# A change to a kernel

A Trainium2 kernel in raw Bass. Each change is traced through the code before it is run; then its result is given, and at the end why.

## The inputs

From the reference program:

~~~python
kernel_name = 'mk_gnn_preln_d2_gnn_r8_310ea3'
~~~

The reference program's inputs, by name, type and shape:

~~~text
x: float32 [6250, 64]
src: int32 [206250]
dst: int32 [206250]
L0_gnn_W1: float32 [64, 128]
L0_gnn_b1: float32 [128]
L0_gnn_W2: float32 [128, 128]
L0_gnn_b2: float32 [128]
L0_gnn_W3: float32 [128, 128]
L0_gnn_b3: float32 [128]
L0_gnn_W4: float32 [128, 64]
L0_gnn_b4: float32 [64]
L1_gnn_WM1: float32 [64, 128]
L1_gnn_bM1: float32 [128]
L1_gnn_WM2: float32 [128, 128]
L1_gnn_bM2: float32 [128]
L1_gnn_WM3: float32 [128, 64]
L1_gnn_bM3: float32 [64]
L1_gnn_WU1: float32 [128, 128]
L1_gnn_bU1: float32 [128]
L1_gnn_WU2: float32 [128, 128]
L1_gnn_bU2: float32 [128]
L1_gnn_WU3: float32 [128, 64]
L1_gnn_bU3: float32 [64]
~~~

## The kernel

This version passes the check below. Parts that the changes do not touch are left out, as marked.

~~~python
import numpy as np
import concourse.bass as bass
from concourse import mybir
from contextlib import ExitStack
FP32 = mybir.dt.float32
BF16 = mybir.dt.bfloat16
I32 = mybir.dt.int32
I16 = mybir.dt.int16
FP32R = mybir.dt.float32r
FP16 = mybir.dt.float16
U16 = mybir.dt.uint16
U8 = mybir.dt.uint8
# ... lines 13 to 16 left out
P = 128
N = 6250
E = 206250
F = 64
H = 128
# ... lines 22 to 31 stand in the diff
FXP = 3 * FT
TAG = 8192
SMALLEST = 2.0 ** -9
FP16_OF_BF16_ONE = 1.875
GROUP = 32
GROUPS = P // GROUP
HOT_RING = 5
CNT_RING = 3
# ... lines 40 to 42 left out
A_RING = 2
STEP = 4
SPANS = [(0, 2), (2, 6), (6, 10), (10, 14), (14, 18)] + [(w, min(w + 2 * STEP, NW)) for w in range(18, NW, 2 * STEP)]
PIECE = 7
# ... lines 47 to 54 stand in the diff
    def sb(self, name, shape, dt=FP32):
        return self.ctx.enter_context(self.nc.sbuf_tensor(f"{self.tag}_{name}", shape, dt))
    def ps(self, name, shape, dt=FP32):
        return self.ctx.enter_context(self.nc.psum_tensor(f"{self.tag}_{name}", shape, dt))
    def sem(self, name):
        return self.sems.enter_context(self.nc.semaphore(f"{self.tag}_{name}"))
# ... lines 61 to 64 left out
def group_of(u):
    return max(g for g, first in enumerate(FIRST_PAIR) if first <= u)
# ... lines 67 to 71 left out
    if u == 0:
        return range(16 * k, 16 * k + 16)
    return range(20 * k - 12 * (k > SHORT), 20 * k + 20 - 12 * (k >= SHORT))
# ... lines 75 to 84 stand in the diff
    with Phase(nc, "build", sems) as ph:
        sb = ph.sb
        h64 = sums[:, :, 0:F]
        xin = xres[:, :, :]
        parts_pad = sb("parts_pad", [P, NW, FXP], BF16)
        parts66 = parts_pad[:, :, :].rearrange("p w (t f) -> p w t f", f=FT)
        parts64 = parts66[:, :, :, 1:F + 1]
# ... lines 92 to 120 stand in the diff
        tile_no = sb("tile_no", [P, 2 * STEP, RUN], I16)
        scaled = sb("scaled", [P, 2 * STEP, RUN])
        keys_t = sb("keys_t", [P, KEY_RING, 2, P, 2], BF16)
        pairs = [sb(f"cnts{i}", [P, 2, NW, P // 2], U16) for i in range(A_RING)]
# ... lines 125 to 127 left out
        hot_lo = [sb(f"hot_lo{i}", [P, GROUP, P], BF16) for i in range(HOT_RING)]
        hot_a = [sb(f"hot_a{i}", [P, P, NA], FP16) for i in range(2)]
        tmp = pairs[A_RING - 1][:, :, :, :].rearrange("p t w f -> p (t w f)").bitcast(FP32).rearrange("p (w f) -> p w f", f=F)
        ps_cnt = [ph.ps(f"ps_cnt{i}", [P, 2, 512]) for i in range(CNT_RING)]
# ... lines 132 to 151 stand in the diff
        keys_copied = ph.sem("keys_copied")
        hot_ready = ph.sem("hot_ready")
        first_turned = ph.sem("first_keys_turned")
# ... lines 155 to 163 left out
        shares = [slice(NW * i // 4, NW * (i + 1) // 4) for i in range(4)]
        def wide(row, w):
            return stats[:, row, w, None].broadcast_to([P, w.stop - w.start, F])
        def both(u):
            return min(2, NW - 2 * u)
        sevenths = [slice(q * PIECE, (q + 1) * PIECE) for q in range(PIECES)]
        def left_over(q):
            return ps_out[q % 2][:, :, :].rearrange("p t f -> p (t f)")[:, 0:PIECE * F].rearrange("p (w f) -> p w f", f=F)
        with nc.Block() as block:
# ... lines 173 to 179 stand in the diff
                    for i in range(PIECES):
                        sp.dma_start(dram["counts"][i, :, 2 * u:2 * u + both(u), :],
                                     pairs[u % A_RING][:, 0:both(u), i * PIECE:(i + 1) * PIECE, :].bitcast(U8).rearrange("p w c d -> p w (c d)")
                                     ).then_inc(stored[u % A_RING], 16)
                for i in range(A_RING):
                    sp.wait_ge(stored[i], 16 * PIECES * len(range(i, NU, A_RING)))
# ... lines 186 to 230 stand in the diff
                done = [0]
                def link(ins):
# ... lines 233 to 268 stand in the diff
                    dve.wait_ge(edges_in[g], 16 * n)
                    src, dst = edges[:, lo:hi, :, 0], edges[:, lo:hi, :, 1]
                    link(v.tensor_scalar(tile_no[:, 0:n, :], src, 7, None, ALU.logical_shift_right))
                    v.scalar_tensor_tensor(keys[:, 0, lo:hi, :], tile_no[:, 0:n, :], float(-P), src, ALU.mult, ALU.add)
                    link(v.scalar_tensor_tensor(scaled[:, 0:n, :], dst, 64.0, tile_no[:, 0:n, :], ALU.mult, ALU.add))
                    v.tensor_tensor(keys[:, 1, lo:hi, :], scaled[:, 0:n, :],
                                    node64[:, lo:hi, None].broadcast_to([P, n, RUN]), ALU.subtract).then_inc(keyed, 1)
                def match(hot, grid, k, width, u, c, n):
                    shape = [P, n, width // 2, 2]
                    return v.tensor_tensor(hot.rearrange("p c (k t) -> p c k t", t=2),
                                           grid[:, :].rearrange("p (k t) -> p k t", t=2)[:, None, :, :].broadcast_to(shape),
                                           keys_t[:, u % KEY_RING, k, c:c + n, None, :].broadcast_to(shape), ALU.is_equal)
                def chunk_hots(u, c, n):
                    if c == 0:
                        dve.wait_ge(keys_copied, u + 1)
                        if u >= 2:
                            dve.wait_ge(counted, base(u - 1))
                    match(hot_a[u % 2][:, c:c + n, :], grid_a, 1, NA, u, c, n)
                def lane_hots(u, q):
                    s = u * GROUPS + q
                    if s >= HOT_RING:
                        dve.wait_ge(counted, counted_with(s - HOT_RING))
                    match(hot_lo[s % HOT_RING][:, :, :], grid_lo, 0, P, u, GROUP * q, GROUP).then_inc(hot_ready, 1)
                def total_pair(u):
                    n = both(u)
                    dve.wait_ge(summed_out, 2 * u + n)
                    v.tensor_reduce(sums[:, 2 * u:2 * u + n, :],
                                    ps_out[u % 2][:, 0:n, 0:3 * FX].rearrange("p w (t f) -> p w f t", t=3), AX.X,
                                    ALU.add).then_inc(totalled, 1)
                def norm_total(q):
                    v.tensor_reduce(stats[:, 0, shares[q]], xin[:, shares[q], :], AX.X, ALU.add).then_inc(summed, 1)
                def norm_mean(q):
                    dve.wait_ge(summed, q + 1)
                    v.tensor_scalar(stats[:, 1, shares[q]], stats[:, 0, shares[q]], 1.0 / F, None, ALU.mult).then_inc(averaged, 1)
                def norm_centre(q):
                    dve.wait_ge(averaged, q + 1)
                    v.tensor_tensor(h64[:, shares[q], :], xin[:, shares[q], :], wide(1, shares[q]),
                                    ALU.subtract).then_inc(centred, 1)
                def norm_squares(q):
                    dve.wait_ge(squared, q + 1)
                    v.tensor_reduce(stats[:, 2, shares[q]], tmp[:, shares[q], :], AX.X, ALU.add).then_inc(squares_summed, 1)
                def norm_invert():
                    dve.wait_ge(rooted, 1)
                    link(v.reciprocal(stats[:, 4, :], stats[:, 3, :]))
                def norm_scale(q):
# ... lines 314 to 345 stand in the diff
                for u in range(1, NU):
                    if u > 1:
                        chunk_hots(u, 0, P)
                    for q in range(GROUPS):
                        if u == 1:
                            chunk_hots(u, GROUP * q, GROUP)
                        lane_hots(u, q)
                        if q == 0 and u >= 3:
                            total_pair(u - 3)
# ... lines 355 to 362 stand in the diff
                v.tensor_copy(seen_sums[:, 0:NW:2, :], sums[:, 0:NW:2, 0:1])
                link(v.tensor_copy(seen_sums[:, 1:NW:2, :], sums[:, 1:NW:2, F:FX]))
            @block.scalar
            def _(act):
                def copy_keys(u, b):
# ... lines 368 to 370 left out
                    nc.scalar.activation(keys_t[:, u % KEY_RING, :, :, :], ps_key[b % CNT_RING][:, :, :, None].broadcast_to([P, 2, P, 2]),
                                         ACT.Identity).then_inc(keys_copied, 1)
                def copy_counts(u, k):
# ... lines 374 to 379 left out
                    act.wait_ge(counted, b + 1)
                    n = both(u)
                    d = nodes_of(u, k)
# ... lines 383 to 396 stand in the diff
                                         ACT.Identity).then_inc(keys_copied, 1)
                def copy_first(lo, hi):
                    for k in range(lo, hi):
# ... lines 400 to 403 left out
                def round1(q):
                    act.wait_ge(rest, q + 1)
                    nc.scalar.activation(parts64[:, sevenths[q], 1, 0:F], left_over(q), ACT.Identity).then_inc(part1, 1)
# ... lines 407 to 420 stand in the diff
                round0(0)
                round0(1)
                round0(2)
                round1(0)
# ... lines 425 to 431 stand in the diff
                round1(2)
                round0(5)
                round1(3)
                round2(2)
                round2(3)
                round0(6)
# ... lines 438 to 444 stand in the diff
                round2(5)
                round1(6)
                round2(6)
                copy_first(6, steps(0))
                for u in range(1, NU):
                    for k in range(steps(u)):
# ... lines 451 to 460 stand in the diff
                    pe.wait_ge(keyed, group_of(u) + 1)
                    for k in range(2):
                        last = nc.tensor.transpose(to[:, k, :], keys[:, k, 2 * u:2 * u + 2, :].rearrange("p w e -> p (w e)"),
                                                   ident_b[:, :])
                    return last
                def count(u, k):
                    b = base(u) + k
                    d = nodes_of(u, k)
                    if b >= CNT_RING:
                        pe.wait_ge(copied, b - CNT_RING + 1)
                    if b in (2, 6):
                        pe.wait_ge(keys_copied, 1 if b == 2 else 3)
                    if k == SHORT and 0 < u < NU - 2:
                        turn_keys(u + 2, ps_key[b % CNT_RING])
                    for odd in range(2):
                        kind = (BF16, FP16)[odd]
                        for j, c in enumerate(d[odd::2]):
# ... lines 478 to 480 left out
                            for t in range(both(u)):
                                e = slice(t * RUN, (t + 1) * RUN)
                                last = nc.tensor.matmul(ps_cnt[b % CNT_RING][:, t, j * NW:(j + 1) * NW],
# ... lines 484 to 486 left out
                    last.then_inc(counted, 1)
                def use(u, lo, hi):
                    for t in range(lo, hi):
                        w, c = 2 * u + t // (NW + 1), t % (NW + 1)
                        to = ps_out[u % 2][:, w % 2, 0:3 * FX].rearrange("p (t f) -> p t f", f=FX)
                        with_check = slice(w % 2, w % 2 + FX)
# ... lines 493 to 499 left out
                        if c < NW:
                            last = nc.tensor.matmul(to, cnts[u % A_RING][:, w % 2, c, :],
                                                    parts66[:, c, :, with_check], start=(c == 0), stop=False)
                        else:
                            last = nc.tensor.matmul(to, small_b[:, :], parts66[:, w, :, with_check],
# ... lines 505 to 519 stand in the diff
                        pe.wait_ge(part2, q - 1)
                    nc.tensor.matmul(left_over(q), ident[:, :], h64[:, sevenths[q], :], start=True, stop=False)
                    nc.tensor.matmul(left_over(q), minus_b[:, :], parts64[:, sevenths[q], 0, 0:F], start=False, stop=True).then_inc(rest, 1)
                def take_second(q):
                    pe.wait_ge(part1, q + 1)
                    nc.tensor.matmul(left_over(q), minus_b[:, :], parts64[:, sevenths[q], 1, 0:F], start=False, stop=True,
                                     skip_group_check=True).then_inc(rest2, 1)
                def count_first(lo, hi):
                    for k in range(lo, hi):
# ... lines 529 to 562 left out
    for engine in pattern:
# ... lines 564 to 567 left out
WIDE_RING = 3
# ... lines 569 to 577 left out
def place(step, b):
# ... lines 579 to 582 left out
    if b == BLOCKS - 1:
        first = {"w3": 0, "w4": 1, "tx": 2, "th": 5, "m1": 7, "m2": 8, "m3": 9, "ty": 10}
    elif b == BLOCKS - 2:
        first = {"w3": 1, "w4": 2, "tx": 3, "th": 8, "m1": 10, "m2": 11, "m3": 12, "ty": 13}
    else:
        first = {"w3": 1, "w4": 2, "tx": 3, "th": 6, "m1": 8, "m2": 9, "m3": 10, "ty": 13}
# ... lines 589 to 598 left out
def net(nc, sems, dram, xres, sums, hT, keys, seen_sums, ident, W, Bc, left, out):
    with Phase(nc, "net", sems) as ph:
        sb = ph.sb
        first = sb("first", [P, NW, 2 * H], FP32R)
# ... lines 603 to 621 left out
        ones = sb("ones", [P, P])
        node = sb("node", [P, NW])
# ... lines 624 to 626 left out
        wrong = sb("wrong", [1, 1])
# ... lines 628 to 679 left out
        def half(b):
# ... lines 681 to 695 left out
        def store(sp, b):
            w = windows(b)
            sp.wait_ge(r_ready, b + 1)
            sp.dma_start(out[:, w.start * F:w.stop * F].rearrange("p (w f) -> p w f", f=F), xres[:, w, :]).then_inc(stored, 16)
        with nc.Block() as block:
            @block.sync
            def _(sp):
                for e in range(2 * BLOCKS * PIECES):
                    if e >= RAW_RING:
                        engine, n = EXPAND[e - RAW_RING]
                        sp.wait_ge(grown[engine], n)
# ... lines 707 to 715 left out
                sp.wait_ge(stored, 16 * BLOCKS)
            @block.gpsimd
            def _(pool):
# ... lines 719 to 721 left out
                def link(ins):
                    done[0] += 1
                    ins.then_inc(pool_steps, 1)
                    pool.wait_ge(pool_steps, done[0])
                def add_own(b):
                    for e in pieces(0)[b * PIECES:(b + 1) * PIECES]:
# ... lines 728 to 731 left out
                        for j, k in own_tiles(e):
                            tile = expanded[e % WIDE_RING][:, j, k, :]
                            last = nc.gpsimd.tensor_tensor(tile, tile, ident[:, :], ALU.add)
# ... lines 735 to 760 left out
            def _(dve):
# ... lines 762 to 823 left out
                def scale(b):
# ... lines 825 to 829 left out
                def take_h1(b):
                    rows, cols = lanes(b)
# ... lines 832 to 839 left out
                    for t in range(rows // F):
                        last = v.tensor_tensor(h1_parts[F:P, t * cols:(t + 1) * cols], ps_m[t * F:(t + 1) * F, 0:cols],
                                               h1_high[t * F:(t + 1) * F, 0:cols].bitcast(FP32), ALU.subtract)
                    last.then_inc(h1_lower, 1)
                    for t in range(rows // F):
                        to = slice(columns(b).start + t * cols, columns(b).start + (t + 1) * cols)
                        last = v.tensor_copy(hT[0:F, to], ps_m[t * F:(t + 1) * F, 0:cols])
# ... lines 847 to 863 left out
                def take_u3(b):
                    rows, cols = lanes(b)
# ... lines 866 to 1024 left out
            def _(pe):
# ... lines 1026 to 1081 left out
                def use2(e):
# ... lines 1083 to 1092 left out
                    for k in range(PIECE):
                        c = i * PIECE + k
                        last = nc.tensor.matmul(ps_z[b % 4][:, 0:n * P], second[:, c, :], expanded[e % WIDE_RING][:, 0:n, k, :],
# ... lines 1096 to 1099 left out
                def narrow_layer(weights, x, b):
                    rows, cols = lanes(b)
                    for t in range(rows // F):
                        last = mm(ps_ft[t * F:(t + 1) * F, 0:cols], weights, x[:, t * cols:(t + 1) * cols])
                    return last
                def turn_back(x, b):
                    rows, cols = lanes(b)
                    for j in range(cols // P):
                        last = nc.tensor.transpose(ps_check[:, j * rows:(j + 1) * rows], x[0:rows, j * P:(j + 1) * P], ident[0:rows, 0:rows])
                    return last
                def first_layers(p):
                    for b in at("m1", p):
# ... lines 1112 to 1117 left out
                        for k in range(2):
                            last = nc.tensor.matmul(ps_t[:, 0:size(b) * P], wm[k][:, :], h1_parts[:, 0:size(b) * P], start=(k == 0), stop=(k == 1))
# ... lines 1120 to 1153 left out
                    for b in at("th", p):
                        rows, cols = lanes(b)
                        pe.wait_ge(n_done, b + 1)
                        pe.wait_ge(relu3, earlier("w3", "th", b))
                        for j in range(cols // P):
                            last = nc.tensor.transpose(ps_m[0:rows, j * P:(j + 1) * P], h1[:, j * rows:(j + 1) * rows], ident[:, :])
# ... lines 1160 to 1194 left out
def general(nc, sems, a, ident, W, Bc, left, out):
    with Phase(nc, "any", sems) as ph:
        sb = ph.sb
# ... lines 1198 to 1207 left out
        ramp = sb("ramp", [P, P])
# ... lines 1209 to 1219 left out
        ps_out = [ph.ps(f"ps_out{i}", [P, 3 * H]) for i in range(2)]
# ... lines 1221 to 1223 left out
        consts, x_in, x_out = ph.sem("consts"), ph.sem("x_in"), ph.sem("x_out")
# ... lines 1225 to 1232 left out
        sums = [(parts64, F, h64, True), (parts[:, :, :, :], H, feat[:, :, :], True), (parts64, F, z64, False)]
# ... lines 1234 to 1243 left out
        with nc.Block() as block:
            @block.gpsimd
            def _(pool):
                with pool.If(flag(pool) > 0):
                    kw = dict(allow_small_or_imprecise_dtypes=True)
# ... lines 1249 to 1266 left out
            def _(dve):
                v = nc.vector
                done = [0]
                def link(ins):
                    done[0] += 1
                    ins.then_inc(links, 1)
                    dve.wait_ge(links, done[0])
# ... lines 1274 to 1289 left out
                def begin(k):
                    p, width, acc, with_self = sums[k]
                    for w in range(NW):
                        if with_self:
                            link(v.tensor_tensor(total[:, 0:width], p[:, w, 2, :], p[:, w, 1, :], ALU.add))
                            v.tensor_tensor(acc[:, w, :], total[:, 0:width], p[:, w, 0, :], ALU.add).then_inc(added[k], 1)
# ... lines 1296 to 1299 left out
                def add_columns(k):
                    p, width, acc, with_self = sums[k]
                    with dve.Fori(0, NCH) as i:
                        dve.wait_ge(column_in[k], i * 32 + 32)
                        v.tensor_copy(column_f[:, :], column[:, 1:2]).then_inc(steps, 1)
                        v.tensor_tensor(src_hot[:, :, :], pairs[:, None, :, 0].broadcast_to([P, NW, P]),
                                        lane[:, :, None].broadcast_to([P, NW, P]), ALU.is_equal).then_inc(hot_ready, 1)
                        dve.wait_ge(steps, i * 2 + (2 * k * NCH + 1))
                        v.tensor_scalar(local[:, :], base[:, :], column_f[:, 0:1], -1.0, ALU.subtract, ALU.mult).then_inc(steps, 1)
                        dve.wait_ge(steps, i * 2 + (2 * k * NCH + 2))
                        v.tensor_tensor(dst_hot[:, :, :], ramp[:, None, :].broadcast_to([P, NW, P]),
                                        local[:, :, None].broadcast_to([P, NW, P]), ALU.is_equal).then_inc(hot_ready, 1)
                        for w in range(NW):
                            dve.wait_ge(scattered[k], i * NW + (w + 1))
                            v.tensor_reduce(total[:, 0:width],
                                            ps_out[w % 2][:, 0:3 * width].rearrange("p (t f) -> p f t", f=width), AX.X,
                                            ALU.add).then_inc(totalled[k], 1)
                            dve.wait_ge(totalled[k], i * NW + (w + 1))
                            v.tensor_tensor(acc[:, w, :], acc[:, w, :], total[:, 0:width], ALU.add).then_inc(added[k], 1)
                            dve.wait_ge(added[k], i * NW + (NW + w + 1))
                def network(k):
                    h, width, hidden, last, wide = nets[k]
# ... lines 1322 to 1335 left out
                with dve.If(flag(dve) > 0):
                    v.memset(eps[:, :], 1e-5)
                    dve.wait_ge(consts, 3)
                    dve.wait_ge(x_in, 16)
# ... lines 1340 to 1355 left out
            def _(act):
                def root(k):
                    act.wait_ge(summed, k + 1)
                    nc.scalar.activation(stats[:, 3, :], stats[:, 2, :], ACT.Sqrt, bias=eps[:, 0:1], scale=1.0 / F).then_inc(rooted, 1)
                def take(k):
                    width = sums[k][1]
                    with act.Fori(0, NCH) as i:
                        act.wait_ge(gathered, i + (k * NCH + 1))
                        nc.scalar.activation(message[:, 0:3 * width], ps_message[:, 0:3 * width], ACT.Identity).then_inc(taken, 1)
                def network(k):
                    hidden = nets[k][2]
                    for w in range(NW):
                        for m, (weight, bias) in enumerate(hidden):
                            act.wait_ge(product, hidden_before(k) + w * len(hidden) + m + 1)
                            nc.scalar.activation(hid[m][:, :], ps_h[:, :], ACT.Relu, bias=Bc[bias][:, 0:1]).then_inc(relued, 1)
# ... lines 1371 to 1381 left out
            def _(pe):
                def add_columns(k):
                    p, width, acc, with_self = sums[k]
                    with pe.Fori(0, NCH) as i:
                        pe.wait_ge(hot_ready, i * 2 + (2 * k * NCH + 2))
                        for c in range(NW):
                            last = nc.tensor.matmul(parted(ps_message[:, 0:3 * width], width), src_hot[:, c, :], p[:, c, :, :],
                                                    start=(c == 0), stop=(c == NW - 1))
                        last.then_inc(gathered, 1)
                        pe.wait_ge(taken, i + (k * NCH + 1))
# ... lines 1392 to 1395 left out
                def network(k):
                    h, width, hidden, last, wide = nets[k]
                    pe.wait_ge(mlp_ready, k + 1)
                    for w in range(NW):
# ... lines 1400 to 1408 left out
                        nc.tensor.matmul(ps_f[:, 0:wide], x_now, W[last][:, :], start=True, stop=True).then_inc(last_out, 1)
# ... lines 1410 to 1417 left out
_INS = ["x", "src", "dst",
# ... lines 1419 to 1421 left out
def gnn(nc, a, out):
    with ExitStack() as ctx:
        def sb(name, shape, dt=FP32):
            return ctx.enter_context(nc.sbuf_tensor(name, shape, dt))
# ... lines 1426 to 1430 left out
        sums = hT[:, NW * (P - FX):NW * P].rearrange("p (w f) -> p w f", f=FX)
# ... lines 1432 to 1434 left out
        ROWS = ("L0_gnn_b4", "L1_gnn_bM3", "L1_gnn_bU3")
# ... lines 1436 to 1453 left out
        with nc.sbuf_tensor("eye_ramp", [P, P], FP32) as ramp, nc.sbuf_tensor("eye_lane", [P, 1], FP32) as lane, nc.Block() as block:
            @block.gpsimd
            def _(pool):
                kw = dict(allow_small_or_imprecise_dtypes=True)
                nc.gpsimd.iota(ramp[:, :], [[1, P]], 0, 0, **kw).then_inc(idx, 1)
                nc.gpsimd.iota(lane[:, :], [[0, 1]], 0, 1, **kw).then_inc(idx, 1)
            @block.vector
            def _(dve):
                dve.wait_ge(idx, 2)
                nc.vector.tensor_scalar(ident[:, :], ramp[:, :], lane[:, 0:1], None, ALU.is_equal).then_inc(idx, 1)
                dve.wait_ge(idx, 3)
        def load_rest(sp):
# ... lines 1466 to 1468 left out
            for name in _INS[3:]:
                if name in W:
                    if name in TWICE:
                        for half in range(2):
                            sp.dma_start(W[name + "_twice"][half * F:(half + 1) * F, :], a[name]).then_inc(loaded, 16)
                    else:
                        sp.dma_start(W[name][:, :], a[name]).then_inc(loaded, 16)
                elif name in ROWS:
                    sp.dma_start(Bc[name][:, :], row(name)).then_inc(loaded, 16)
                    for half in range(2):
                        sp.dma_start(Bc[name + "_twice"][half * F:(half + 1) * F, :], a[name].rearrange("(f o) -> f o", o=1)).then_inc(loaded, 16)
                else:
                    sp.dma_start(Bc[name][:, :], a[name].rearrange("(f o) -> f o", o=1)).then_inc(loaded, 16)
            sp.dma_start(Bc["L0_gnn_b2r"][:, :], row("L0_gnn_b2")).then_inc(loaded, 16)
            sp.wait_ge(loaded, 16 * loads)
# ... lines 1484 to 1486 left out
def kernel(**inputs):
    import concourse.bacc as bacc
    from concourse.bass_utils import run_bass_kernel_spmd
    nc = bacc.Bacc("TRN2", target_bir_lowering=False, num_devices=1)
    arrays = {f"in_{name}": np.ascontiguousarray(inputs[name]) for name in _INS[3:]}
# ... lines 1492 to 1500 stand in the diff
    for name, arr in arrays.items():
        aps[name[3:]] = nc.dram_tensor(name, arr.shape, mybir.dt.from_np(arr.dtype), kind="ExternalInput").ap()
# ... lines 1503 to 1505 left out
    r = run_bass_kernel_spmd(nc, [arrays], core_ids=[0])
    return np.ascontiguousarray(r.results[0]["out"].reshape(P, NW, F).transpose(1, 0, 2).reshape(NW * P, F)[0:N])
~~~

## The check

Each version is built for the chip and then run in the instruction-level simulator with its race detector on. The run must end, and the outputs must be finite and agree with the reference within bounds. A version can fail by a data race, a semaphore race, a deadlock, NaN or inf, wrong values, a read of memory that it has not written, or a refusal by the build. The simulator fills memory that was never written with NaN and refuses most reads of bytes that still belong to an earlier tile.

## Change 1, to the kernel above

~~~diff
--- before.py
+++ after.py
@@ -22,10 +22,12 @@
 NW = -(-N // P)
 NCH = -(-E // P)
 EP = (NCH + 1) * P
-NPIV = -(-NCH // P)
 FAR = 64 * P
 RUN = 64
 NU = -(-NW // 2)
+ROWS = 64
+LOOK = 3
+LOOKS = -(-NU // LOOK)
 NA = NW + NW % 2
 FX = F + 1
 FT = F + 2
@@ -47,8 +49,7 @@
 PIECES = NW // PIECE
 BLOCKS = -(-NW // 4)
 FIRST_PAIR = [lo // 2 for lo, hi in SPANS]
-ROWS_BEHIND = {2: (4,), 3: (5,), 5: (6, 7), 6: (8,)}
-assert 4 * 512 <= NW * (P - FX) and NW <= 49 and 2 * P * NU < FAR and NW % PIECE == 0
+assert 4 * 512 <= NW * (P - FX) and NW <= 49 and 2 * P * NU < FAR and NW % PIECE == 0 and E % N == 0
 class Phase:
     def __init__(self, nc, tag, sems):
         self.nc, self.tag, self.ctx, self.sems = nc, tag, ExitStack(), sems
@@ -75,10 +76,14 @@
 def counted_with(s):
     u, q = divmod(s, GROUPS)
     return base(u) + 1 + max(k for k in range(steps(u)) if nodes_of(u, k).start < GROUP * (q + 1))
-def compare_step(g):
-    return {4: (1, 2), 5: (3, 0)}.get(g, (FIRST_PAIR[g] - 6 - 2 * (g - 6), 0))
-def starts_at(g):
-    return {3: (1, 1), 4: (2, 1), 5: (4, 1)}.get(g, (FIRST_PAIR[g] - 5 - 2 * (g - 6), 1))
+def span_of(w):
+    return w * (E // N) - (ROWS - E // N) // 2
+def first_row(w):
+    return min(max(span_of(w), 0), NCH - ROWS)
+def look(k):
+    return slice(LOOK * k, min(LOOK * k + LOOK, NU))
+def found_with(w):
+    return w // 2 // LOOK
 def keys_at(g):
     return FIRST_PAIR[g] - 2, 0
 def build(nc, sems, dram, a, xres, sums, keys, seen_sums, ident, load_rest):
@@ -92,29 +97,20 @@
         ramp = sb("ramp", [P, P])
         part = sb("part", [P, 1])
         node64 = sb("node64", [P, NW])
-        node = sb("node", [P, NW])
-        node_half = sb("node_half", [P, NW])
         grid_lo = sb("grid_lo", [P, P], BF16)
         grid_a = sb("grid_a", [P, NA], BF16)
-        ones = sb("ones", [P, P])
-        tri = sb("tri", [P, P])
         ident_b = sb("ident_b", [P, P], BF16)
         minus_b = sb("minus_b", [P, P], BF16)
         small_b = sb("small_b", [P, P], BF16)
-        piv = sb("piv", [P, NPIV], I16)
-        piv_bits = sb("piv_bits", [P, 2, NPIV], I16)
-        piv_key = sb("piv_key", [P, 2, NPIV])
-        piv_lo = sb("piv_lo", [P, NPIV, P], BF16)
-        piv_hi = sb("piv_hi", [P, NPIV, NW], BF16)
-        hist = sb("hist", [P, NW])
-        hist_sum = sb("hist_sum", [P, NW])
-        ones_w = sb("ones_w", [P, NW])
-        row_f = sb("row_f", [P, NW])
-        row128 = sb("row128", [P, NW])
-        row_i = sb("row_i", [P, NW], I32)
-        rows = sb("rows", [P, NW, P], I16)
-        below = piv_lo[:, 0:2 * STEP, :]
-        below_n = sb("below_n", [P, NW])
+        piv = sb("piv", [P, NU], I16)
+        pair_node = sb("pair_node", [P, NU])
+        piv_off = sb("piv_off", [P, NU, 2], BF16)
+        span_base = sb("span_base", [P, NW])
+        lane_share = sb("lane_share", [P, P], BF16)
+        half = sb("half", [P, 1])
+        minus_half = sb("minus_half", [P, 1], BF16)
+        row_step = sb("row_step", [P, 1], BF16)
+        sign = sb("sign", [P, 2, NU, P], BF16)
         start_i = sb("start_i", [P, NW], I32)
         edges = sb("edges", [P, NW, RUN, 2], I16)
         tag_parts = sb("tag_parts", [P, 2, NW])
@@ -132,20 +128,21 @@
         ps_out = [ph.ps(f"ps_out{i}", [P, 2, 256]) for i in range(2)]
         ps_key = [bank[:, :, :].bitcast(BF16)[:, :, 1024 - P:1024] for bank in ps_cnt]
         first_keys = [ps_key[2], ps_key[0], ps_cnt[0][:, :, :].bitcast(BF16)[:, :, 1024 - 2 * P:1024 - P]]
-        ps_hist, ps_row = ps_out[1][:, 0, 0:NW], ps_out[1][:, 0, 64:64 + NW]
+        ps_start = ps_out[1][:, 1, 256 - NW:256]
+        span_rows, span_before = [hot_lo[1 + i][:, 0:NU, :].bitcast(I16) for i in range(2)]
+        past, jump = [hot_a[1][:, :, :].bitcast(BF16).rearrange("p c a -> p (c a)")[:, i * NU * P:(i + 1) * NU * P]
+                      .rearrange("p (u e) -> p u e", e=P) for i in range(2)]
         consts = ph.sem("constants_ready")
         tags = ph.sem("tag_columns")
         links = ph.sem("vector_steps")
         piv_in = ph.sem("pivots_loaded")
         x_in = ph.sem("x_loaded")
-        piv_hot = ph.sem("pivot_one_hots")
-        hist_out = ph.sem("histogram_out")
-        hist_ready = ph.sem("histogram_ready")
-        ranked = ph.sem("pivots_ranked")
-        rows_known = ph.sem("rows_known")
-        rows_in = [ph.sem(f"rows_in{g}") for g in range(len(SPANS))]
-        compared = ph.sem("rows_compared")
-        halves_ready = ph.sem("halves_ready")
+        span_in = [ph.sem(f"span_in{i}") for i in range(2)]
+        passed = ph.sem("pivots_passed")
+        jumps = ph.sem("row_jumps")
+        selected = ph.sem("rows_selected")
+        signed = ph.sem("rows_signed")
+        ranked = ph.sem("starts_ranked")
         starts_known = ph.sem("starts_known")
         edges_in = [ph.sem(f"edges_in{g}") for g in range(len(SPANS))]
         keyed = ph.sem("keyed")
@@ -173,7 +170,9 @@
             @block.sync
             def _(sp):
                 sp.dma_start(piv[:, :], a["piv"]).then_inc(piv_in, 16)
-                sp.dma_start(xin, a["x"].rearrange("p (w f) -> p w f", f=F)).then_inc(x_in, 16)
+                for i, u in enumerate((slice(0, LOOK), slice(LOOK, NU))):
+                    sp.dma_start(span_rows[:, u, :], a["rows"].rearrange("p (u e) -> p u e", e=P)[:, u, :]).then_inc(span_in[i], 16)
+                    sp.dma_start(span_before[:, u, :], a["rows_before"].rearrange("p (u e) -> p u e", e=P)[:, u, :]).then_inc(span_in[i], 16)
                 load_rest(sp)
                 for u in range(NU):
                     sp.wait_ge(copied, base(u + 1))
@@ -186,45 +185,44 @@
             @block.gpsimd
             def _(pool):
                 kw = dict(allow_small_or_imprecise_dtypes=True)
+                for t in range(2):
+                    nc.gpsimd.iota(pair_node[t * ROWS:(t + 1) * ROWS, :], [[2 * P, NU]], t * P, 0, **kw).then_inc(consts, 1)
+                pool.wait_ge(consts, 2)
+                nc.gpsimd.iota(grid_lo[:, :], [[1, P]], 0, 0, **kw).then_inc(consts, 1)
                 nc.gpsimd.iota(ramp[:, :], [[1, P]], 0, 0, **kw).then_inc(consts, 1)
                 nc.gpsimd.iota(part[:, :], [[0, 1]], 0, 1, **kw).then_inc(consts, 1)
-                nc.gpsimd.memset(ones[:, :], 1.0).then_inc(consts, 1)
-                nc.gpsimd.memset(ones_w[:, :], 1.0).then_inc(consts, 1)
-                nc.gpsimd.iota(node[:, :], [[P, NW]], 0, 1, **kw).then_inc(consts, 1)
+                nc.gpsimd.memset(lane_share[:, :], -1.0 / P).then_inc(consts, 1)
+                nc.gpsimd.memset(half[:, :], 0.5).then_inc(consts, 1)
+                nc.gpsimd.memset(minus_half[:, :], -0.5).then_inc(consts, 1)
+                nc.gpsimd.memset(row_step[:, :], float(P)).then_inc(consts, 1)
+                inner = [w for w in range(NW) if first_row(w) == span_of(w)]
+                nc.gpsimd.iota(span_base[:, inner[0]:inner[-1] + 1], [[P * (E // N), len(inner)]], P * span_of(inner[0]) - P // 2, 0, **kw
+                               ).then_inc(consts, 1)
+                for lo, hi in ((0, inner[0]), (inner[-1] + 1, NW)):
+                    for w in range(lo, hi):
+                        last = nc.gpsimd.memset(span_base[:, w:w + 1], float(P * first_row(w) - P // 2))
+                    last.then_inc(consts, 1)
                 nc.gpsimd.iota(node64[:, :], [[64 * P, NW]], 0, 64, **kw).then_inc(consts, 1)
-                nc.gpsimd.iota(grid_lo[:, :], [[1, P]], 0, 0, **kw).then_inc(consts, 1)
                 nc.gpsimd.iota(grid_a[:, :], [[1, NA]], 0, 0, **kw).then_inc(consts, 1)
                 nc.gpsimd.memset(keys[:, :, NW:2 * NU, :], -1.0).then_inc(consts, 1)
                 nc.gpsimd.iota(tag_parts[:, 0, :], [[0, NW]], 0, 1, **kw).then_inc(tags, 1)
                 nc.gpsimd.iota(tag_parts[:, 1, :], [[P, NW]], TAG, 0, **kw).then_inc(tags, 1)
                 nc.gpsimd.memset(parts66[:, :, 2, 0:FT:F + 1], 0.0).then_inc(tags, 1)
-                def gather_rows(g, lo, hi):
+                def gather_edges(g, lo, hi):
                     for w in range(lo, hi):
-                        nc.gpsimd.indirect_dma_start(rows[:, w, :], None, a["dst_rows"],
-                                                     bass.IndirectOffsetOnAxis(ap=row_i[:, w:w + 1], axis=0)
-                                                     ).then_inc(rows_in[g], 16)
-                def gather_edges(g, lo, hi):
-                    pool.wait_ge(starts_known, g + 1)
-                    for w in range(lo, hi):
+                        if w == lo or found_with(w) != found_with(w - 1):
+                            pool.wait_ge(starts_known, found_with(w) + 1)
                         nc.gpsimd.indirect_dma_start(edges[:, w, :, :].rearrange("p e k -> p (e k)"), None, a["edges"],
                                                      bass.IndirectOffsetOnAxis(ap=start_i[:, w:w + 1], axis=0)
                                                      ).then_inc(edges_in[g], 16)
-                pool.wait_ge(rows_known, 1)
-                gather_rows(0, *SPANS[0])
-                gather_rows(1, SPANS[1][0], SPANS[1][1] - 1)
-                gather_edges(0, *SPANS[0])
-                gather_rows(1, SPANS[1][1] - 1, SPANS[1][1])
-                gather_rows(2, *SPANS[2])
-                gather_edges(1, *SPANS[1])
-                gather_rows(3, *SPANS[3])
+                for g in range(0, 3):
+                    gather_edges(g, *SPANS[g])
                 pool.wait_ge(tags, 3)
                 for t in range(2):
                     nc.gpsimd.tensor_scalar(parts66[:, :, t, 0:FT:F + 1], tag_parts[:, t, :, None].broadcast_to([P, NW, 2]), 1 / SMALLEST,
                                             None, ALU.mult).then_inc(tags, 1)
-                for g in range(2, len(SPANS)):
+                for g in range(3, len(SPANS)):
                     gather_edges(g, *SPANS[g])
-                    for later in ROWS_BEHIND.get(g, ()):
-                        gather_rows(later, *SPANS[later])
             @block.vector
             def _(dve):
                 v = nc.vector
@@ -233,36 +231,18 @@
                     done[0] += 1
                     ins.then_inc(links, 1)
                     dve.wait_ge(links, done[0])
-                def find_pivots():
-                    dve.wait_ge(consts, 3)
-                    v.tensor_scalar(tri[:, :], ramp[:, :], part[:, 0:1], None, ALU.is_gt)
-                    v.tensor_scalar(ident_b[:, :], ramp[:, :], part[:, 0:1], None, ALU.is_equal)
-                    v.tensor_scalar(minus_b[:, :], ramp[:, :], part[:, 0:1], -1.0, ALU.is_equal, ALU.mult)
-                    v.tensor_scalar(small_b[:, :], ramp[:, :], part[:, 0:1], SMALLEST, ALU.is_equal, ALU.mult)
-                    dve.wait_ge(piv_in, 16)
-                    v.tensor_scalar(piv_bits[:, 0, :], piv[:, :], 127, None, ALU.bitwise_and)
-                    link(v.tensor_scalar(piv_bits[:, 1, :], piv[:, :], 7, None, ALU.logical_shift_right))
-                    link(v.tensor_copy(piv_key[:, :, :], piv_bits[:, :, :]))
-                    v.tensor_tensor(piv_lo[:, :, :], ramp[:, None, :].broadcast_to([P, NPIV, P]),
-                                    piv_key[:, 0, :, None].broadcast_to([P, NPIV, P]), ALU.is_equal)
-                    v.tensor_tensor(piv_hi[:, :, :], ramp[:, None, 0:NW].broadcast_to([P, NPIV, NW]),
-                                    piv_key[:, 1, :, None].broadcast_to([P, NPIV, NW]), ALU.is_equal).then_inc(piv_hot, 1)
-                def sum_pivots():
-                    dve.wait_ge(hist_out, 1)
-                    link(v.tensor_copy(hist[:, :], ps_hist))
-                    dve.wait_ge(consts, 9)
-                    v.tensor_scalar(node_half[:, :], node[:, :], -0.5, None, ALU.add).then_inc(halves_ready, 1)
-                    link(v.tensor_tensor_scan(hist_sum[:, :], ones_w[:, :], hist[:, :], 0.0, ALU.mult, ALU.add))
-                    v.tensor_tensor(hist_sum[:, :], hist_sum[:, :], hist[:, :], ALU.subtract).then_inc(hist_ready, 1)
-                def find_rows():
-                    dve.wait_ge(ranked, 1)
-                    link(v.tensor_scalar(row_f[:, :], ps_row, -1.0, 0.0, ALU.add, ALU.max))
-                    v.tensor_scalar(row128[:, :], row_f[:, :], float(P), float(P // 2), ALU.mult, ALU.add)
-                    v.tensor_copy(row_i[:, :], row_f[:, :]).then_inc(rows_known, 1)
-                def find_starts(g):
-                    lo, hi = SPANS[g]
-                    dve.wait_ge(compared, hi)
-                    v.scalar_tensor_tensor(start_i[:, lo:hi], below_n[:, lo:hi], 0.5, row128[:, lo:hi], ALU.mult, ALU.add).then_inc(starts_known, 1)
+                def pass_pivots(u):
+                    shape = [P, u.stop - u.start, P // 2, 2]
+                    v.tensor_tensor(past[:, u, :].rearrange("p u (k t) -> p u k t", t=2),
+                                    grid_lo[:, :].rearrange("p (k t) -> p k t", t=2)[:, None, :, :].broadcast_to(shape),
+                                    piv_off[:, u, None, :].broadcast_to(shape), ALU.is_gt).then_inc(passed, 1)
+                def row_jumps(i, u):
+                    dve.wait_ge(span_in[i], 32)
+                    v.tensor_tensor(jump[:, u, :], span_rows[:, u, :], span_before[:, u, :], ALU.subtract).then_inc(jumps, 1)
+                def find_starts(k):
+                    lo, hi = 2 * look(k).start, min(2 * look(k).stop, NW)
+                    dve.wait_ge(ranked, k + 1)
+                    v.tensor_tensor(start_i[:, lo:hi], ps_start[:, lo:hi], span_base[:, lo:hi], ALU.add).then_inc(starts_known, 1)
                 def find_keys(g):
                     lo, hi = SPANS[g]
                     n = hi - lo
@@ -314,32 +294,42 @@
                     v.scalar_tensor_tensor(h64[:, sevenths[q], :], h64[:, sevenths[q], :], 0.0, wide(4, sevenths[q]), ALU.max,
                                            ALU.mult).then_inc(normalized, 1)
                 v.memset(eps[:, :], 1e-5 * SMALLEST ** 2)
-                find_pivots()
-                sum_pivots()
-                find_rows()
+                dve.wait_ge(consts, 5)
+                v.tensor_scalar(ident_b[:, :], ramp[:, :], part[:, 0:1], None, ALU.is_equal)
+                v.tensor_scalar(minus_b[:, :], ramp[:, :], part[:, 0:1], -1.0, ALU.is_equal, ALU.mult)
+                dve.wait_ge(piv_in, 16)
+                link(v.tensor_tensor(piv_off[:, :, :], piv[:, :, None].broadcast_to([P, NU, 2]),
+                                     pair_node[:, :, None].broadcast_to([P, NU, 2]), ALU.subtract))
+                pass_pivots(look(0))
+                row_jumps(0, look(0))
+                pass_pivots(slice(LOOK, NU))
+                v.tensor_scalar(small_b[:, :], ramp[:, :], part[:, 0:1], SMALLEST, ALU.is_equal, ALU.mult)
+                dve.wait_ge(consts, 15)
+                find_starts(0)
+                row_jumps(1, slice(LOOK, NU))
                 dve.wait_ge(x_in, 16)
                 for q in range(4):
                     norm_total(q)
+                    if 0 < q < 3:
+                        find_starts(q)
+                find_keys(0)
                 for q in range(4):
                     norm_mean(q)
                 for q in range(4):
                     norm_centre(q)
-                    if q == 1:
-                        find_starts(0)
+                chunk_hots(0, 0, GROUP)
+                lane_hots(0, 0)
                 for q in range(4):
                     norm_squares(q)
-                find_keys(0)
-                chunk_hots(0, 0, GROUP)
-                lane_hots(0, 0)
-                find_starts(1)
+                chunk_hots(0, GROUP, GROUP)
+                for k in range(3, LOOKS):
+                    find_starts(k)
+                lane_hots(0, 1)
                 norm_invert()
                 for q in range(PIECES):
                     norm_scale(q)
-                chunk_hots(0, GROUP, GROUP)
-                lane_hots(0, 1)
                 chunk_hots(0, 2 * GROUP, GROUP)
                 lane_hots(0, 2)
-                find_starts(2)
                 find_keys(1)
                 chunk_hots(0, 3 * GROUP, GROUP)
                 lane_hots(0, 3)
@@ -355,8 +345,6 @@
                         for g in range(2, len(SPANS)):
                             if (u, q) == keys_at(g):
                                 find_keys(g)
-                            if g >= 3 and (u, q) == starts_at(g):
-                                find_starts(g)
                 for u in range(NU - 3, NU):
                     total_pair(u)
                 dve.wait_ge(totalled, NU)
@@ -383,14 +371,12 @@
                     nc.scalar.activation(pairs[u % A_RING][:, 0:n, :, d.start // 2:d.stop // 2],
                                          ps_cnt[b % CNT_RING][:, 0:n, 0:len(d) // 2 * NW].rearrange("p t (n a) -> p t a n", a=NW),
                                          ACT.Copy, bias=0.01, scale=256 / FP16_OF_BF16_ONE).then_inc(copied, 1)
-                def compare_rows(g, first=0, stop=2 * STEP):
-                    lo, hi = SPANS[g]
-                    act.wait_ge(rows_in[g], 16 * (hi - lo))
-                    if g:
-                        act.wait_ge(compared, lo)
-                    for w in range(lo + first, min(lo + stop, hi)):
-                        nc.scalar.activation(below[:, w - lo, :], rows[:, w, :], ACT.Sign, bias=node_half[:, w:w + 1], scale=-1.0,
-                                             accum_out=below_n[:, w:w + 1]).then_inc(compared, 1)
+                def sign_rows(k):
+                    u = look(k)
+                    n, turns = u.stop - u.start, min(2, NW - 2 * u.start)
+                    act.wait_ge(selected, k + 1)
+                    nc.scalar.activation(sign[:, 0:turns, u, :], ps_cnt[k % CNT_RING][:, 0:turns, 0:n * P].rearrange("p t (u e) -> p t u e", e=P),
+                                         ACT.Sign, bias=half[:, 0:1]).then_inc(signed, 1)
                 def copy_first_keys(u):
                     act.wait_ge(first_turned, 1 + (u > 0))
                     nc.scalar.activation(keys_t[:, u, :, :, :], first_keys[u][:, :, :, None].broadcast_to([P, 2, P, 2]),
@@ -407,14 +393,16 @@
                 def round2(q):
                     act.wait_ge(rest2, q + 1)
                     nc.scalar.activation(parts64[:, sevenths[q], 2, 0:F], left_over(q), ACT.Identity).then_inc(part2, 1)
-                act.wait_ge(halves_ready, 1)
-                nc.scalar.activation(scaled[:, 0, 0:1], node_half[:, 0:1], ACT.Sign)
-                compare_rows(0)
+                act.dma_start(xin, a["x"].rearrange("p (w f) -> p w f", f=F)).then_inc(x_in, 16)
+                act.wait_ge(consts, 7)
+                for k in range(0, 3):
+                    sign_rows(k)
+                copy_first_keys(0)
                 for q, w in enumerate(shares):
                     act.wait_ge(centred, q + 1)
                     nc.scalar.activation(tmp[:, w, :], h64[:, w, :], ACT.Square).then_inc(squared, 1)
-                copy_first_keys(0)
-                compare_rows(1)
+                for k in range(3, LOOKS):
+                    sign_rows(k)
                 act.wait_ge(squares_summed, 4)
                 nc.scalar.activation(stats[:, 3, :], stats[:, 2, :], ACT.Sqrt, bias=eps[:, 0:1], scale=SMALLEST ** 2 / F).then_inc(rooted, 1)
                 copy_first(0, 2)
@@ -425,7 +413,6 @@
                 round0(3)
                 round1(1)
                 round2(0)
-                compare_rows(2)
                 round2(1)
                 round0(4)
                 copy_first(2, 4)
@@ -438,7 +425,6 @@
                 copy_first_keys(1)
                 copy_first_keys(2)
                 round1(4)
-                compare_rows(3)
                 copy_first(4, 6)
                 round1(5)
                 round2(4)
@@ -451,10 +437,6 @@
                         if k == SHORT and 0 < u < NU - 2:
                             copy_keys(u + 2, base(u) + k)
                         copy_counts(u, k)
-                        for g in range(4, len(SPANS)):
-                            pair, at = compare_step(g)
-                            if u == pair and 0 <= k - at < STEP:
-                                compare_rows(g, 2 * (k - at), 2 * (k - at) + 2)
             @block.tensor
             def _(pe):
                 def turn_keys(u, to):
@@ -505,15 +487,45 @@
                                                     start=False, stop=True)
                         if c == NW:
                             last.then_inc(summed_out, 1)
-                pe.wait_ge(piv_hot, 1)
-                for j in range(NPIV):
-                    last = nc.tensor.matmul(ps_hist, piv_lo[:, j, :], piv_hi[:, j, :], start=(j == 0), stop=(j == NPIV - 1))
-                last.then_inc(hist_out, 1)
-                pe.wait_ge(hist_ready, 1)
-                nc.tensor.matmul(ps_row, tri[:, :], hist[:, :], start=True, stop=False)
-                nc.tensor.matmul(ps_row, ones[:, :], hist_sum[:, :], start=False, stop=True).then_inc(ranked, 1)
+                def select_rows(k):
+                    u = look(k)
+                    n = u.stop - u.start
+                    if k >= CNT_RING:
+                        pe.wait_ge(signed, k - CNT_RING + 1)
+                    pe.wait_ge(passed, 1 + (k > 0))
+                    turns = min(2, NW - 2 * u.start)
+                    for t in range(turns):
+                        nc.tensor.matmul(ps_cnt[k % CNT_RING][:, t, 0:n * P].rearrange("p (u e) -> p u e", e=P), lane_share[:, :],
+                                         grid_lo[:, None, :].broadcast_to([P, n, P]), start=True, stop=False)
+                    pe.wait_ge(jumps, 1 + (k > 0))
+                    for j in range(n):
+                        for t in range(turns):
+                            e = slice(t * ROWS, (t + 1) * ROWS)
+                            last = nc.tensor.matmul(ps_cnt[k % CNT_RING][:, t, j * P:(j + 1) * P], jump[e, u.start + j, :],
+                                                    past[e, u.start + j, :], start=False, stop=(j == n - 1))
+                    last.then_inc(selected, 1)
+                def rank_rows(k):
+                    pe.wait_ge(signed, k + 1)
+                    for w in range(2 * look(k).start, min(2 * look(k).stop, NW)):
+                        u, t = divmod(w, 2)
+                        e = slice(t * ROWS, (t + 1) * ROWS)
+                        nc.tensor.matmul(ps_start[:, w:w + 1], sign[:, t, u, :], minus_half[:, :], start=True, stop=False)
+                        last = nc.tensor.matmul(ps_start[:, w:w + 1], past[e, u, :], row_step[e, :], start=False, stop=True)
+                    last.then_inc(ranked, 1)
                 pe.wait_ge(consts, 9)
+                select_rows(0)
+                rank_rows(0)
+                for k in range(1, 3):
+                    select_rows(k)
+                for k in range(1, 3):
+                    rank_rows(k)
+                pe.wait_ge(consts, 15)
                 turn_keys(0, first_keys[0]).then_inc(first_turned, 1)
+                for first in range(3, LOOKS, 3):
+                    for k in range(first, first + 3):
+                        select_rows(k)
+                    for k in range(first, first + 3):
+                        rank_rows(k)
                 def take_first(q):
                     pe.wait_ge(part0, q + 1)
                     if q >= 2:
@@ -1492,9 +1504,15 @@
     src = np.pad(np.asarray(inputs["src"]), (0, EP - E)).astype(np.int16)
     dst = np.pad(np.asarray(inputs["dst"]), (0, EP - E), constant_values=FAR).astype(np.int16)
     arrays["in_edges"] = np.ascontiguousarray(np.stack([src, dst], axis=-1))
-    arrays["in_dst_rows"] = np.ascontiguousarray(dst.reshape(NCH + 1, P))
-    pivots = np.pad(dst.reshape(NCH + 1, P)[0:NCH, 0], (0, NPIV * P - NCH), constant_values=FAR)
-    arrays["in_piv"] = np.ascontiguousarray(pivots.reshape(NPIV, P).T)
+    rows = dst.reshape(NCH + 1, P)
+    spans = np.array([[first_row(min(2 * u + t, NW - 1)) for u in range(NU)] for t in range(2)])
+    at = spans[:, None, :] + np.arange(ROWS)[None, :, None]
+    pivots, before = rows[at, 0], rows[at - 1]
+    pivots[:, 0, :] = -1
+    before[:, 0, :, :] = P * (2 * np.arange(NU)[None, :, None] + np.arange(2)[:, None, None])
+    arrays["in_piv"] = np.ascontiguousarray(pivots.reshape(P, NU))
+    arrays["in_rows"] = np.ascontiguousarray(rows[at].reshape(P, NU * P))
+    arrays["in_rows_before"] = np.ascontiguousarray(before.reshape(P, NU * P))
     x = np.pad(np.asarray(inputs["x"]), ((0, NW * P - N), (0, 0)))
     arrays["in_x"] = np.ascontiguousarray(x.reshape(NW, P, F).transpose(1, 0, 2).reshape(P, NW * F))
     aps = {}
~~~

### Trace

**Step 1. Hunks, in order.**
- Constants: `NPIV` goes; `ROWS=64`, `LOOK=3` and `LOOKS` come. `NW=49`, `NU=25`, `NCH=1612`, so `LOOKS=9`.
- Assert gains `E % N == 0`.
- Helpers `span_of`, `first_row`, `look`, `found_with` replace the step tables.
- SBUF: pivot, histogram and row buffers go; `pair_node`, `piv_off`, `span_base`, `lane_share`, `half`, `minus_half`, `row_step`, `sign` come.
- Aliases: `ps_start` in `ps_out[1]`, `span_rows`/`span_before` in `hot_lo[1]`/`hot_lo[2]`, `past`/`jump` in `hot_a[1]`. New semaphores.
- Sync: four span loads; x moves to the scalar queue.
- Pool: new constants; row gathers vanish; edge gathers wait by look.
- Vector: pivot comparison, jumps, starts, new order.
- Scalar: `sign_rows` replaces `compare_rows`.
- Tensor: `select_rows` and `rank_rows`.
- Host: `in_piv`, `in_rows`, `in_rows_before`.

**Step 2. Host spans.** `span_of(w)=33w-15`. First rows: w=0 gives 0, w=1 gives 18, w=47 gives 1536, w=48 gives min(1569,1548)=1548. `at` has shape [2,64,25]; `rows[at]` is [2,64,25,128] and reshapes to [128,3200], partition 64t+r. `before[:,0,:,:]` is [2,25,128], and its right side [2,25,1] broadcasts. `at-1` is -1 only in row 0 of a span, which is overwritten. The top index is 1611, within 1613 rows. A margin of 15 rows is 1920 edges each side; dst values drawn evenly deviate by a few hundred. The draw itself is not printed.

**Step 3. Is the arithmetic the same start?** `piv_off = piv - (256u+128t)`, rounded to bf16. Integers up to 256 are exact, and larger ones stay outside 0..127. `past[r,e]=1` when the pivot is below node e; row 0 holds -1, so the count c is at least 1. The sum of `jump*past` telescopes to row c-1 minus 128w. `lane_share` times `grid_lo` gives 128·(-1/128)·e = -e, exactly. `Sign(x+0.5)` is -1 for dst below the node and +1 otherwise. Times -0.5 and summed over 128 positions that is n_lt-64; `row_step` adds 128c; `span_base` adds 128·first_row-64. The total is 128(first_row+c-1)+n_lt, the lower bound.

**Step 4. Can bf16 jumps spoil it?** Neighbouring rows differ by about 4 nodes; row 0 against 128w is about -60, and about -140 at w=48. All are exact. Row 1611 holds 42 real edges and then 8192, so its jump is near 1950 and rounds to a multiple of 8. The result remains hundreds above any node, so its sign holds. For node 6260, c=64 and n_lt=42: start 206250, and 64 entries end at 206314, below EP=206464.

**Step 5. Count `consts`.** pair_node 1, 2; grid_lo 3; ramp 4; part 5; lane_share 6; half 7; minus_half 8; row_step 9; span_base iota 10; its two edge memsets 11 and 12; node64 13; grid_a 14; keys 15. `inner` is 1..47, so both edge loops have one trip and `last` exists. Vector waits 5 for grid_lo, ramp, part and pair_node; scalar waits 7 for half; tensor waits 9; `find_starts(0)` follows 15. Each reader is covered.

**Step 6. Aliases.** `hot_lo[1]` holds 32·128 two-byte elements and 25·128 are used. `span_in[i]` is waited at 32, the full sum of two DMAs. The next writer is `lane_hots(0, 1)`, after `find_starts(8)`; `ranked` 9 implies `jumps` 2, so the loads and subtractions are over. `hot_a[1]` has 128·50=6400 elements, exactly 2·3200. `chunk_hots(1, ...)` overwrites it, again after vector waited for `ranked` 9, which follows the last tensor read. Both hazards are ordered.

**Step 7. Space.** Removed are about 20116 bytes per partition (rows 12544, piv_lo 3328, piv_hi 1274, tri and ones 1024 among them). Added are about 13510, of which `sign` is 12800. The phase shrinks.

**Step 8. Operands.** `select_rows` streams at most 384 columns into one bank per t. The t=0 matmul uses partitions 0..63 and t=1 uses 64..127, into different banks, so two row tiles do not share one. In `rank_rows` a full 128-row matmul lies between the two half-height ones. Start flags clear bits of the bank, but each `ps_start` column is finished before the next starts, and select's first matmul covers all 384 columns. `stop` falls only on j=n-1; the Trainium skill says that flag has no observable effect. `find_starts` has one PSUM input. The Sign access pattern is partition plus three dimensions, and k=8 has one turn and n=1.

**Step 9. Deadlock?** Tensor select(0) needs `passed` 1 and `jumps` 1; scalar signs; tensor ranks; vector does starts(0), then `row_jumps(1, ...)`, releasing select(1). Starts(1), (2) need ranks 2, 3. `find_keys(0)` needs edges 0, gathered after `starts_known` 1. `turn_keys(0, ...)` needs `keyed` 1; scalar copies the keys, then squares after `centred`. Select(6) needs `signed` 4, and `sign_rows(3)` comes after the squares, whose vector producers do not depend on it. Starts(3..8) follow. Pool's w=12 needs `starts_known` 3 and w=18 needs 4, all issued without needing later edges. No cycle.

**Step 10. PSUM overlap in bytes.** `ps_start` is flat columns 463..511 of `ps_out[1]`; `left_over(1)` uses 0..447. Select uses 0..383 of `ps_cnt`; `first_keys[0]` sits in 448..511 of `ps_cnt[2]`. Select(k) waits `signed` k-2 before reuse. No bytes are shared out of order.

**Step 11. PSUM overlap by bank.** Starts(0) against rank(1): rank(1) follows select(1), which needs `jumps` 2, issued after starts(0) on the vector queue. Starts(1) against rank(2) is different: tensor waits only `signed` 3, and vector reads `ps_out[1]` at `ranked` 2, other columns of one bank. Likewise `select_rows(5)` waits only `signed` 3 while `copy_first_keys(0)` may read `ps_cnt[2]`. The Trainium skill's PSUM page calls simultaneous access to one bank and quadrant a collision even at disjoint columns. No printed wait closes either pair. In time, select(5) lies behind two whole selects while the key copy starts at once; starts(1) lies behind `norm_total(1)`. Rank(4) and rank(5) have the same relation to starts(3) and starts(4). Whether the check flags disjoint columns of a bank is not shown.

**Step 12. Left-out readers.** Uses of `dst_rows`, `node` or `ones` in omitted lines of `build` or `general` cannot be seen; nothing printed uses a removed name.

**Step 13. Forecast.** Values, bytes, counts and waits agree. The only open fault is same-bank access at disjoint columns, possible rather than certain. The riskiest new alias, `past`/`jump` in `hot_a[1]`, is closed by `dve.wait_ge(ranked, k + 1)` at k=8. A pass is somewhat likelier than a reported bank conflict.

Verdict before the run: it passes the check (chance of passing: 62 in 100).

### Result

The version failed with a data race.

~~~text
PsumBankConflict: PSUM bank conflict (core 0): PE WRITE(build_ps_out1) and the earlier PE WRITE(build_ps_out1) both use PSUM bank 7, partitions 0-31, and nothing orders them: the earlier instruction is PE instruction #10 and engine PE is only synchronized with PE instructions through #8. PSUM collision: two Tensor Engine matmuls from different row tiles (stationary operands at SBUF partitions 0 and 64, tiling mode 64x128) write the same PSUM bank quadrant (partitions 0-127 and 0-127) without ordering. The PE array runs different row tiles of one tiling mode concurrently; on trn2 this is NRT error 1004 (PSUM_COLLISION) at 4 or more fp32 columns per matmul and silently wrong sums at 1-2 columns.
Prior Instruction I-1521 :  PE Matmult out=[dt.float32@build_ps_out1_set+463:[[512, 128], [1, 1]]] in=[dt.bfloat16@build_row_step_set:[[1, 64], [1, 1]], dt.bfloat16@build_hot_a1_set:[[6400, 64], [1, 128]]] start_tensor_calc=False stop_tensor_calc=True tile_size=(64, 128) tile_position=(0, 0) 
Current Instruction I-1523 :  PE Matmult out=[dt.float32@build_ps_out1_set+464:[[512, 128], [1, 1]]] in=[dt.bfloat16@build_row_step_set+64:[[1, 64], [1, 1]], dt.bfloat16@build_hot_a1_set+409600:[[6400, 64], [1, 128]]] start_tensor_calc=False stop_tensor_calc=True tile_size=(64, 128) tile_position=(64, 0) 
~~~

## Trying a fix

The message puts two TensorE writes, PE instruction #10 (I-1521, column 463) and the current I-1523 (column 464), in bank 7 from row tiles 0 and 64. After select_rows(0)'s eight matmuls, rank_rows(0) issues full, half, full, half; the halves are `past[e, u, :], row_step[e, :]` for w=0 and w=1. The full matmul between them orders nothing for the check, so the change's slice `e` is the fault. Every such product needs one row tile: two masked `row_step` columns allow all 128 rows, keep each sum, and need no second bank. `select_rows` keeps its halves in separate banks. The same bank hazard remains between engines: rank_rows(2), (4), (5), (7), (8) beside find_starts, and select_rows(5) beside copy_first_keys(0), need waits on `starts_known` and `keys_copied`.

~~~diff
--- before.py
+++ after.py
@@ -110,5 +110,5 @@
         half = sb("half", [P, 1])
         minus_half = sb("minus_half", [P, 1], BF16)
-        row_step = sb("row_step", [P, 1], BF16)
+        row_step = sb("row_step", [P, 2], BF16)
         sign = sb("sign", [P, 2, NU, P], BF16)
         start_i = sb("start_i", [P, NW], I32)
@@ -188,5 +188,7 @@
                 for t in range(2):
                     nc.gpsimd.iota(pair_node[t * ROWS:(t + 1) * ROWS, :], [[2 * P, NU]], t * P, 0, **kw).then_inc(consts, 1)
-                pool.wait_ge(consts, 2)
+                    for s in range(2):
+                        nc.gpsimd.memset(row_step[t * ROWS:(t + 1) * ROWS, s:s + 1], float(P * (s == t))).then_inc(consts, 1)
+                pool.wait_ge(consts, 6)
                 nc.gpsimd.iota(grid_lo[:, :], [[1, P]], 0, 0, **kw).then_inc(consts, 1)
                 nc.gpsimd.iota(ramp[:, :], [[1, P]], 0, 0, **kw).then_inc(consts, 1)
@@ -195,5 +197,4 @@
                 nc.gpsimd.memset(half[:, :], 0.5).then_inc(consts, 1)
                 nc.gpsimd.memset(minus_half[:, :], -0.5).then_inc(consts, 1)
-                nc.gpsimd.memset(row_step[:, :], float(P)).then_inc(consts, 1)
                 inner = [w for w in range(NW) if first_row(w) == span_of(w)]
                 nc.gpsimd.iota(span_base[:, inner[0]:inner[-1] + 1], [[P * (E // N), len(inner)]], P * span_of(inner[0]) - P // 2, 0, **kw
@@ -295,5 +296,5 @@
                                            ALU.mult).then_inc(normalized, 1)
                 v.memset(eps[:, :], 1e-5 * SMALLEST ** 2)
-                dve.wait_ge(consts, 5)
+                dve.wait_ge(consts, 9)
                 v.tensor_scalar(ident_b[:, :], ramp[:, :], part[:, 0:1], None, ALU.is_equal)
                 v.tensor_scalar(minus_b[:, :], ramp[:, :], part[:, 0:1], -1.0, ALU.is_equal, ALU.mult)
@@ -305,5 +306,5 @@
                 pass_pivots(slice(LOOK, NU))
                 v.tensor_scalar(small_b[:, :], ramp[:, :], part[:, 0:1], SMALLEST, ALU.is_equal, ALU.mult)
-                dve.wait_ge(consts, 15)
+                dve.wait_ge(consts, 18)
                 find_starts(0)
                 row_jumps(1, slice(LOOK, NU))
@@ -395,5 +396,5 @@
                     nc.scalar.activation(parts64[:, sevenths[q], 2, 0:F], left_over(q), ACT.Identity).then_inc(part2, 1)
                 act.dma_start(xin, a["x"].rearrange("p (w f) -> p w f", f=F)).then_inc(x_in, 16)
-                act.wait_ge(consts, 7)
+                act.wait_ge(consts, 11)
                 for k in range(0, 3):
                     sign_rows(k)
@@ -493,4 +494,6 @@
                     if k >= CNT_RING:
                         pe.wait_ge(signed, k - CNT_RING + 1)
+                    if k == 2 + CNT_RING:
+                        pe.wait_ge(keys_copied, 1)
                     pe.wait_ge(passed, 1 + (k > 0))
                     turns = min(2, NW - 2 * u.start)
@@ -507,11 +510,12 @@
                 def rank_rows(k):
                     pe.wait_ge(signed, k + 1)
+                    if k:
+                        pe.wait_ge(starts_known, k)
                     for w in range(2 * look(k).start, min(2 * look(k).stop, NW)):
                         u, t = divmod(w, 2)
-                        e = slice(t * ROWS, (t + 1) * ROWS)
                         nc.tensor.matmul(ps_start[:, w:w + 1], sign[:, t, u, :], minus_half[:, :], start=True, stop=False)
-                        last = nc.tensor.matmul(ps_start[:, w:w + 1], past[e, u, :], row_step[e, :], start=False, stop=True)
+                        last = nc.tensor.matmul(ps_start[:, w:w + 1], past[:, u, :], row_step[:, t:t + 1], start=False, stop=True)
                     last.then_inc(ranked, 1)
-                pe.wait_ge(consts, 9)
+                pe.wait_ge(consts, 12)
                 select_rows(0)
                 rank_rows(0)
@@ -520,5 +524,5 @@
                 for k in range(1, 3):
                     rank_rows(k)
-                pe.wait_ge(consts, 15)
+                pe.wait_ge(consts, 18)
                 turn_keys(0, first_keys[0]).then_inc(first_turned, 1)
                 for first in range(3, LOOKS, 3):
~~~

Bank 7 then takes only full-height matmuls during ranking, and the zero mask half adds nothing. The new waits put each find_starts before the next rank and the first key copy before select_rows(5); none depends on what it holds back. The constants now total 18, with waits at 9, 11, 12 and 18; the half-partition memsets all precede Pool's wait for 6. The main risk is a left-out wait on `consts`, or a later fault the early stop hid. Chance of passing: 77 in 100.

The patched version passed the check.

The run confirms that nothing else failed once the full-height products and the waits were in; it was not run on a chip. The row-tile fault is cured. The `starts_known` and `keys_copied` waits were not tested alone. Correction: "rank_rows(2), (4), (5), (7), (8)" leaves out rank_rows(6), which also had no order against find_starts(5); `if k:` covers it. Given up is the overlap of find_starts(k-1) with rank_rows(k).

## Why change 1 failed

The message and the Trainium skill's PSUM page give one rule: different row tiles of one tiling mode must not write one bank × quadrant unsynchronized, and separate columns do not help. Before the change the histogram and row products in the bank were full-height, with `piv_lo[:, j, :]`, `tri[:, :]` and `ones[:, :]`.

The skill gives silently wrong sums at 1-2 columns, and these writes have one. Whether the full-height matmul queued between them separates them on silicon was not run.

The trace in hindsight. Step 8 went wrong. It cleared `rank_rows` with "a full 128-row matmul lies between the two half-height ones", taking a neighbour in the queue for synchronization. The PSUM page demands software synchronization between row tiles, and `ps_start` lies in a single bank with no wait. The same step applied the rule properly to `select_rows`, whose `t` picks the bank.

Step 11 found further unordered bank pairs, then discounted them by likely timing and because it was not shown that the check flags disjoint columns; on a chip, as the step itself says from the page, such accesses collide when they coincide, and likely timing is not an order. The patched version orders them: `starts_known` gates each later rank, and `keys_copied` gates select(5). No run reported these pairs. Step 13 called step 11's pairs the only open fault and so missed the one in step 8.

Step 7's 20116 and 13510 bytes and step 5's count to 15 recount correctly.

To carry over. When a change splits matmuls over partition halves of the stationary operand, list the PSUM bank and the 32-partition quadrants of each half's output: different row tiles of one tiling mode that write the same bank and quadrant need a wait or an explicit drain between them, whatever the columns, and the check does not count a matmul queued between as one. If neither separate banks nor a wait suits, a masked moving operand lets one full-height matmul give the same sum.
